# Start-up scheduling of the first batch's weight product: its PSUM place and the waits on the tensor and scalar engines around the bias table

A Trainium2 kernel in raw Bass, reviewed for correctness before it was run.

## The reference

~~~python
import numpy as np
import jax
import jax.numpy as jnp
def _softmax(x, axis=-1):
    return jax.nn.softmax(x, axis=axis)
def _gelu(x):
    return jax.nn.gelu(x, approximate=True)
def _silu(x):
    return jax.nn.silu(x)
def _sigmoid(x):
    return jax.nn.sigmoid(x)
def _layernorm(x, axis=-1, eps=1e-05):
    m = jnp.mean(x, axis=axis, keepdims=True)
    v = jnp.var(x, axis=axis, keepdims=True)
    return (x - m) / jnp.sqrt(v + eps)
def _scatter_add(tgt, idx, src, axis=0):
    return tgt.at[idx].add(src)
def _segment_sum(src, seg, n):
    return jax.ops.segment_sum(src, seg, n)
kernel_name = 'mk_cond_resid_d4_seqx_r2_5446cb'
def setup_inputs(seed: int=0):
    np.random.seed(seed)
    _w = jnp.asarray
    def _rec_inputs():
        import jax
        import jax.numpy as jnp
        _rk = jax.random.key(seed)
        x = -0.000125 + 0.9999 * jax.random.normal(jax.random.fold_in(_rk, 1), (32, 128, 2048), jnp.float32)
        _lenS = 128 - jax.random.randint(jax.random.fold_in(_rk, 7), (32,), 0, max(1, 128 // 4) + 1, jnp.int32)
        _lenS2 = 128 - jax.random.randint(jax.random.fold_in(_rk, 8), (32,), 0, max(1, 128 // 4) + 1, jnp.int32)
        cond_128 = 0.0061147 + 1.02565 * jax.random.normal(jax.random.fold_in(_rk, 11), (32, 128), jnp.float32)
        fside_S_0 = -0.022604 + 0.987366 * jax.random.normal(jax.random.fold_in(_rk, 12), (128,), jnp.float32)
        return (x, cond_128, fside_S_0)
    x, cond_128, fside_S_0 = _rec_inputs()
    def _L0_cond_setup():
        import jax, jax.numpy as jnp
        import numpy as np
        from jax import lax
        N, C_IN, L = (32, 128, 2048)
        C_OUT, K, GROUPS = (128, 9, 4)
        C_DIM, PAD, STRIDE = (128, 4, 1)
        key = jax.random.key(seed)
        k1, k2, k3, k4, k5 = jax.random.split(key, 5)
        x = jax.random.normal(k1, (N, C_IN, L), dtype=jnp.float32)
        c = jax.random.normal(k2, (N, C_DIM), dtype=jnp.float32)
        weight = jax.random.normal(k3, (C_OUT, C_IN // GROUPS, K), dtype=jnp.float32)
        c_weight = jax.random.normal(k4, (C_OUT, C_DIM), dtype=jnp.float32)
        bias = jax.random.normal(k5, (C_OUT,), dtype=jnp.float32)
        return {'x': x, 'c': c, 'weight': weight, 'c_weight': c_weight, 'bias': bias}
    _L0_cond_all = _L0_cond_setup()
    _L0_cond_in = {k: v for k, v in _L0_cond_all.items() if k in ('weight', 'c_weight')}
    del _L0_cond_all
    def _L1_cond_setup():
        import jax, jax.numpy as jnp
        import numpy as np
        K = 8
        T = 1.0
        D_EMBD = 128
        IN_C = 128
        OUT_C = 128
        BS = 32
        H = 2048
        HID = 128
        key = jax.random.key(seed)
        ks = jax.random.split(key, 10)
        s = lambda fan_in: 1.0 / np.sqrt(fan_in)
        return {'x': jax.random.normal(ks[0], (BS, IN_C, H), dtype=jnp.float32), 'embedding': jax.random.normal(ks[1], (BS, D_EMBD), dtype=jnp.float32), 'W0': jax.random.normal(ks[2], (D_EMBD, HID), dtype=jnp.float32) * s(D_EMBD), 'b0': jnp.zeros((HID,), dtype=jnp.float32), 'W1': jax.random.normal(ks[3], (HID, HID), dtype=jnp.float32) * s(HID), 'b1': jnp.zeros((HID,), dtype=jnp.float32), 'W2': jax.random.normal(ks[4], (HID, K), dtype=jnp.float32) * s(HID), 'b2': jnp.zeros((K,), dtype=jnp.float32), 'weight': jax.random.normal(ks[5], (K, OUT_C, IN_C, 1), dtype=jnp.float32) * s(IN_C), 'bias_k': jax.random.normal(ks[6], (K, OUT_C), dtype=jnp.float32) * 0.1}
    _L1_cond_all = _L1_cond_setup()
    _L1_cond_in = {k: v for k, v in _L1_cond_all.items() if k in ('W0', 'b0', 'W1', 'b1', 'W2', 'b2', 'weight', 'bias_k')}
    del _L1_cond_all
    def _L2_cond_setup():
        import jax, jax.numpy as jnp
        import numpy as np
        K = 8
        T = 1.0
        D_EMBD = 128
        IN_C = 128
        OUT_C = 128
        BS = 32
        H = 2048
        HID = 128
        key = jax.random.key(seed)
        ks = jax.random.split(key, 10)
        s = lambda fan_in: 1.0 / np.sqrt(fan_in)
        return {'x': jax.random.normal(ks[0], (BS, IN_C, H), dtype=jnp.float32), 'embedding': jax.random.normal(ks[1], (BS, D_EMBD), dtype=jnp.float32), 'W0': jax.random.normal(ks[2], (D_EMBD, HID), dtype=jnp.float32) * s(D_EMBD), 'b0': jnp.zeros((HID,), dtype=jnp.float32), 'W1': jax.random.normal(ks[3], (HID, HID), dtype=jnp.float32) * s(HID), 'b1': jnp.zeros((HID,), dtype=jnp.float32), 'W2': jax.random.normal(ks[4], (HID, K), dtype=jnp.float32) * s(HID), 'b2': jnp.zeros((K,), dtype=jnp.float32), 'weight': jax.random.normal(ks[5], (K, OUT_C, IN_C, 1), dtype=jnp.float32) * s(IN_C), 'bias_k': jax.random.normal(ks[6], (K, OUT_C), dtype=jnp.float32) * 0.1}
    _L2_cond_all = _L2_cond_setup()
    _L2_cond_in = {k: v for k, v in _L2_cond_all.items() if k in ('W0', 'b0', 'W1', 'b1', 'W2', 'b2', 'weight', 'bias_k')}
    del _L2_cond_all
    def _L3_cond_setup():
        import jax, jax.numpy as jnp
        import numpy as np
        from jax import lax
        N, C_IN, L = (32, 128, 2048)
        C_OUT, K, GROUPS = (128, 9, 4)
        C_DIM, PAD, STRIDE = (128, 4, 1)
        key = jax.random.key(seed)
        k1, k2, k3, k4, k5 = jax.random.split(key, 5)
        x = jax.random.normal(k1, (N, C_IN, L), dtype=jnp.float32)
        c = jax.random.normal(k2, (N, C_DIM), dtype=jnp.float32)
        weight = jax.random.normal(k3, (C_OUT, C_IN // GROUPS, K), dtype=jnp.float32)
        c_weight = jax.random.normal(k4, (C_OUT, C_DIM), dtype=jnp.float32)
        bias = jax.random.normal(k5, (C_OUT,), dtype=jnp.float32)
        return {'x': x, 'c': c, 'weight': weight, 'c_weight': c_weight, 'bias': bias}
    _L3_cond_all = _L3_cond_setup()
    _L3_cond_in = {k: v for k, v in _L3_cond_all.items() if k in ('weight', 'c_weight')}
    del _L3_cond_all
    return {'x': x, 'cond_128': cond_128, 'fside_S_0': fside_S_0, 'L0_cond_weight': _L0_cond_in['weight'], 'L0_cond_c_weight': _L0_cond_in['c_weight'], 'L1_cond_W0': _L1_cond_in['W0'], 'L1_cond_b0': _L1_cond_in['b0'], 'L1_cond_W1': _L1_cond_in['W1'], 'L1_cond_b1': _L1_cond_in['b1'], 'L1_cond_W2': _L1_cond_in['W2'], 'L1_cond_b2': _L1_cond_in['b2'], 'L1_cond_weight': _L1_cond_in['weight'], 'L1_cond_bias_k': _L1_cond_in['bias_k'], 'L2_cond_W0': _L2_cond_in['W0'], 'L2_cond_b0': _L2_cond_in['b0'], 'L2_cond_W1': _L2_cond_in['W1'], 'L2_cond_b1': _L2_cond_in['b1'], 'L2_cond_W2': _L2_cond_in['W2'], 'L2_cond_b2': _L2_cond_in['b2'], 'L2_cond_weight': _L2_cond_in['weight'], 'L2_cond_bias_k': _L2_cond_in['bias_k'], 'L3_cond_weight': _L3_cond_in['weight'], 'L3_cond_c_weight': _L3_cond_in['c_weight']}
def reference(x, cond_128, fside_S_0, L0_cond_weight, L0_cond_c_weight, L1_cond_W0, L1_cond_b0, L1_cond_W1, L1_cond_b1, L1_cond_W2, L1_cond_b2, L1_cond_weight, L1_cond_bias_k, L2_cond_W0, L2_cond_b0, L2_cond_W1, L2_cond_b1, L2_cond_W2, L2_cond_b2, L2_cond_weight, L2_cond_bias_k, L3_cond_weight, L3_cond_c_weight):
    import jax
    import jax.numpy as jnp
    def _L0_cond_ref(x, c, weight, c_weight, bias):
        import jax, jax.numpy as jnp
        import numpy as np
        from jax import lax
        N, C_IN, L = (32, 128, 2048)
        C_OUT, K, GROUPS = (128, 9, 4)
        C_DIM, PAD, STRIDE = (128, 4, 1)
        out = lax.conv_general_dilated(x, weight, window_strides=(STRIDE,), padding=[(PAD, PAD)], dimension_numbers=('NCH', 'OIH', 'NCH'), feature_group_count=GROUPS)
        ctx = jnp.einsum('nd,od->no', c, c_weight)
        out = out + ctx[:, :, None] + bias[None, :, None]
        return out
    def _L1_cond_ref(x, embedding, W0, b0, W1, b1, W2, b2, weight, bias_k):
        import jax, jax.numpy as jnp
        import numpy as np
        K = 8
        T = 1.0
        D_EMBD = 128
        IN_C = 128
        OUT_C = 128
        BS = 32
        H = 2048
        HID = 128
        h = jax.nn.gelu(embedding @ W0 + b0, approximate=False)
        h = jax.nn.gelu(h @ W1 + b1, approximate=False)
        att = jax.nn.softmax((h @ W2 + b2) / T, axis=-1)
        agg_w = jnp.einsum('bk,koi->boi', att, weight[..., 0])
        agg_b = att @ bias_k
        out = jnp.einsum('boi,bih->boh', agg_w, x) + agg_b[:, :, None]
        return out
    def _L2_cond_ref(x, embedding, W0, b0, W1, b1, W2, b2, weight, bias_k):
        import jax, jax.numpy as jnp
        import numpy as np
        K = 8
        T = 1.0
        D_EMBD = 128
        IN_C = 128
        OUT_C = 128
        BS = 32
        H = 2048
        HID = 128
        h = jax.nn.gelu(embedding @ W0 + b0, approximate=False)
        h = jax.nn.gelu(h @ W1 + b1, approximate=False)
        att = jax.nn.softmax((h @ W2 + b2) / T, axis=-1)
        agg_w = jnp.einsum('bk,koi->boi', att, weight[..., 0])
        agg_b = att @ bias_k
        out = jnp.einsum('boi,bih->boh', agg_w, x) + agg_b[:, :, None]
        return out
    def _L3_cond_ref(x, c, weight, c_weight, bias):
        import jax, jax.numpy as jnp
        import numpy as np
        from jax import lax
        N, C_IN, L = (32, 128, 2048)
        C_OUT, K, GROUPS = (128, 9, 4)
        C_DIM, PAD, STRIDE = (128, 4, 1)
        out = lax.conv_general_dilated(x, weight, window_strides=(STRIDE,), padding=[(PAD, PAD)], dimension_numbers=('NCH', 'OIH', 'NCH'), feature_group_count=GROUPS)
        ctx = jnp.einsum('nd,od->no', c, c_weight)
        out = out + ctx[:, :, None] + bias[None, :, None]
        return out
    x = x + _L0_cond_ref(x, cond_128, L0_cond_weight, L0_cond_c_weight, fside_S_0)
    x = x + _L1_cond_ref(x, cond_128, L1_cond_W0, L1_cond_b0, L1_cond_W1, L1_cond_b1, L1_cond_W2, L1_cond_b2, L1_cond_weight, L1_cond_bias_k)
    x = x + _L2_cond_ref(x, cond_128, L2_cond_W0, L2_cond_b0, L2_cond_W1, L2_cond_b1, L2_cond_W2, L2_cond_b2, L2_cond_weight, L2_cond_bias_k)
    x = x + _L3_cond_ref(x, cond_128, L3_cond_weight, L3_cond_c_weight, fside_S_0)
    return x
_drawn_inputs = setup_inputs
def setup_inputs(seed=0):
    import zlib
    import numpy as np
    out = dict(_drawn_inputs(seed))
    spreads = {'L1_cond_b0': (0.0, 0.699),
     'L1_cond_b1': (0.0, 0.491),
     'L1_cond_b2': (0.0, 0.386),
     'L2_cond_b0': (0.0, 0.746),
     'L2_cond_b1': (0.0, 0.38),
     'L2_cond_b2': (0.0, 0.436)}
    factors = {'L1_cond_bias_k': 38.07, 'L2_cond_bias_k': 40.526}
    for name, (base, spread) in spreads.items():
        noise = np.random.default_rng([zlib.crc32(name.encode()), seed]).standard_normal(out[name].shape)
        drawn = base * np.exp(spread * noise) if base else spread * noise
        out[name] = jnp.asarray(drawn.astype(out[name].dtype))
    for name, factor in factors.items():
        out[name] = (out[name] * factor).astype(out[name].dtype)
    return out
~~~

## The kernel before

This version passed the check below.

Parts that the change does not touch are left out, as marked.

~~~python
from contextlib import ExitStack
import concourse.bass as bass
from concourse import mybir
F32 = mybir.dt.float32
F32R = mybir.dt.float32r
ALU = mybir.AluOpType
ACT = mybir.ActivationFunctionType
AX = mybir.AxisListType
N, C, L = 32, 128, 2048
G = 4
GC = C // G
TAPS, PAD = 9, 4
PH = C // GC
S = L // PH
SHIFTS = TAPS + PH - 1
TURNS = 3 * SHIFTS
K = 8
D = 128
DMA = 16
RELAY = G * DMA
SQ = 32
RUNS = 4
ATT = 2 * K
BIAS = 2 * G + 1
MIXED = K + 2
PLANED = 2
def conditioned_residual_kernel(nc, x, cond, side, conv0_w, ctx0_w, mix1, mix2, conv3_w, ctx3_w, out):
    ctx = ExitStack()
    with ctx:
        def sb(name, shape, dt=F32):
            return ctx.enter_context(nc.sbuf_tensor(name, shape, dt))
        def sem(name):
            return ctx.enter_context(nc.semaphore(name))
# ... lines 34 to 91 left out
        ps = ctx.enter_context(nc.psum_tensor("ps", [C, 8, 512], F32))
        conv_w_in = [sem(f"conv_w_in{l}") for l in range(2)]
        ctx_w_in = [sem(f"ctx_w_in{l}") for l in range(2)]
        cond_arrived = sem("cond_arrived")
        columns_done = sem("columns_done")
        zeros_done = sem("zeros_done")
        hidden_w_in = [sem(f"hidden_w_in{m}") for m in range(2)]
        key_w_in = sem("key_w_in")
        key_b_in = sem("key_b_in")
        bias_k_in = sem("bias_k_in")
        mix1_arrived = sem("mix1_arrived")
        mix2_arrived = sem("mix2_arrived")
        ident_step = sem("ident_step")
        fold_done = sem("fold_done")
        of_group_done = sem("of_group_done")
        taps_zeroed = sem("taps_zeroed")
        taps_raw_step = [sem(f"taps_raw_step{l}") for l in range(2)]
        taps_hi_done = [sem(f"taps_hi_done{l}") for l in range(2)]
        taps_lo_done = [sem(f"taps_lo_done{l}") for l in range(2)]
        mlp_rows_in = sem("mlp_rows_in")
        condT_psum = sem("condT_psum")
        condT_done = sem("condT_done")
        ctxT_psum = sem("ctxT_psum")
        ctxT_done = sem("ctxT_done")
        ctx_psum = sem("ctx_psum")
        ctx_cols_done = sem("ctx_cols_done")
        gelu_tables = sem("gelu_tables")
        exp_tables = sem("exp_tables")
        bias_psum = sem("bias_psum")
        bias_tab_done = sem("bias_tab_done")
        hidden_psum = sem("hidden_psum")
        hidden_done = sem("hidden_done")
        logits_psum = sem("logits_psum")
        max_done = sem("max_done")
        exp_done = sem("exp_done")
        att_step = sem("att_step")
        spread_done = sem("spread_done")
        attT_psum = sem("attT_psum")
        attT_done = sem("attT_done")
        att_tab_psum = sem("att_tab_psum")
        att_tab_done = sem("att_tab_done")
        agg_psum = sem("agg_psum")
        agg_done = sem("agg_done")
        mixed_psum = sem("mixed_psum")
        mixed_step = sem("mixed_step")
        mix2T_psum = sem("mix2T_psum")
        mix2T_done = sem("mix2T_done")
        halo_done = sem("halo_done")
        x0_halves = [sem(f"x0_half{h}") for h in range(2)]
        x_loaded = [sem(f"x_loaded{i}") for i in range(2)]
        x_planed = sem("x_planed")
        x_hi_done = sem("x_hi_done")
        x_lo_done = sem("x_lo_done")
        conv0_done = sem("conv0_done")
        y_hi_done = sem("y_hi_done")
        y_lo_done = sem("y_lo_done")
        mats_step = sem("mats_step")
        prod_done = sem("prod_done")
        prod_summed = sem("prod_summed")
        prod_hi_done = sem("prod_hi_done")
        prod_lo_done = sem("prod_lo_done")
        mix_w_spread = [sem(f"mix_w_spread{i}") for i in range(2)]
        mix_done = sem("mix_done")
        z_hi_done = sem("z_hi_done")
        z_lo_done = sem("z_lo_done")
        conv3_done = sem("conv3_done")
        out_act = sem("out_act")
        out_dve = sem("out_dve")
        out_relaid = sem("out_relaid")
        out_woven = sem("out_woven")
        upper_turned = sem("upper_turned")
        upper_runs = sem("upper_runs")
        upper_biased = sem("upper_biased")
        lower_relaid = sem("lower_relaid")
        lower_woven = sem("lower_woven")
        last_conv_done = [sem(f"last_conv_done{h}") for h in range(2)]
        last_evac = [sem(f"last_evac{h}") for h in range(2)]
        last_turned = [sem(f"last_turned{h}") for h in range(2)]
        last_runs = [sem(f"last_runs{h}") for h in range(2)]
        last_biased = [sem(f"last_biased{h}") for h in range(2)]
        out_stored = [sem(f"out_stored{i}") for i in range(2)]
        block = ctx.enter_context(nc.Block())
        def wait(eng, s, value):
            if not isinstance(value, int) or value > 0:
                eng.wait_ge(s, value)
        class Step:
            def __init__(self, half, parity):
                self.half, self.parity, self.i = half, parity, 2 * half + parity
            def has(self, d):
                return not isinstance(self.half, int) or 0 <= self.i + d < N
            def at(self, i):
                return isinstance(self.half, int) and self.i == i
            def par(self, d):
                return (self.parity + d) % 2
            def pair(self, d):
                return self.half + (self.parity + d) // 2
        LOOP = (2, (N - 4) // 2)
        ALL = [Step(i // 2, i % 2) for i in range(N + 1)]
        def bank(t, d):
            return G * t.par(d)
        def prod_at(t, d):
            if t.at(-d):
                return ps[:, 7:8, 384:512]
            if t.at(1 - d):
                return ps[:, 0:1, 0:C]
            return ps[:, bank(t, d - 1):bank(t, d - 1) + G, 0:C]
        def planes(buf, s):
            return buf[:, PH * s.start:PH * s.stop].rearrange("c (s p) -> c p s", p=PH)
        def half(h):
            return slice(h * S // 2, (h + 1) * S // 2)
        z_last = (x_hi[0], x_lo[0])
        def z_home(t, d):
            return z_last if t.at(N - 1 - d) else (z_hi, z_lo)
        HALF = S // 2
        upper_mid = x_in[0][:, 0:2 * S].rearrange("c (g s) -> c g s", g=2)
        upper_out = x_in[0][:, 2 * S:4 * S].rearrange("c (g s) -> c g s", g=2)
        last_mid = x_in[1][:, :].rearrange("c (h g s) -> c h g s", h=2, g=G)
        last_out = x_planes[:, :, :].rearrange("c p s -> c (p s)").rearrange("c (h g s) -> c h g s", h=2, g=G)
        def blocks(mid):
            return mid.rearrange("c (p o b) -> c b o p", p=PH, o=SQ // PH)
        def columns_of(mid):
            return mid.rearrange("c (p r j) -> c j p r", p=PH, r=SQ)
        def positions(run):
            return run.rearrange("c (j s p) -> c j p s", s=SQ, p=PH)
        def last_bank(h):
            return G * (1 - h)
        def phase_columns(w, l, p):
            view = w[l][:, p:p + TAPS, :]
            return view[:, :, GC * p:GC * p + GC] if l == 0 else view[:, :, p:C:PH]
        def rows(r):
            return slice(GC * r, GC * r + GC)
        @block.sync
        def _(sp):
            def load_x(t, d):
                b = t.i + d
                if isinstance(b, int) and b - 2 < PLANED:
                    wait(sp, x_lo_done, b - 1)
                else:
                    sp.wait_ge(x_planed, b - 1 - PLANED)
                sp.dma_start(x_in[t.par(d)][:, :], x[b]).then_inc(x_loaded[t.par(d)], DMA)
            def relay_out(t, d):
                b = t.i + d
                sp.wait_ge(out_act, 2 * (b + 1))
                sp.wait_ge(out_dve, 2 * (b + 1))
                wait(sp, out_woven, b)
                for g in range(G):
                    sp.dma_start(out_planes[rows(g), :, :], out_taps[:, g, :])\
                      .then_inc(out_relaid, DMA)
            def store(t, d):
                b = t.i + d
                sp.wait_ge(out_woven, b + 1)
                sp.dma_start(out[b], out_sb[t.par(d)][:, :]).then_inc(out_stored[t.par(d)], DMA)
            def spread_mix_w(t, d):
                b = t.i + d
                sp.wait_ge(prod_hi_done, b + 1)
                sp.wait_ge(prod_lo_done, b + 1)
                wait(sp, mix_done, PH * (b - 1))
                for p in range(PH):
                    sp.dma_start(mix_w[t.par(d)][rows(p), :, :, :].rearrange("o g h z -> o g (h z)").bitcast(F32),
                                 prod[:, :, :].rearrange("m h z -> m (h z)").bitcast(F32))\
                      .then_inc(mix_w_spread[t.par(d)], DMA)
            def one(t):
                if t.has(-2):
                    relay_out(t, -2)
                if t.has(3):
                    load_x(t, 3)
                if t.at(2):
                    spread_mix_w(t, 0)
                if t.has(-2):
                    store(t, -2)
                if t.has(1) and not t.at(1):
                    spread_mix_w(t, 1)
            for h in range(2):
                sp.dma_start(x_in[0][:, h * L // 2:(h + 1) * L // 2], x[0, :, h * L // 2:(h + 1) * L // 2])\
                  .then_inc(x0_halves[h], DMA)
            for l, m in enumerate((mix1, mix2)):
                sp.dma_start(mlp_w[l][0], m[0]).then_inc(hidden_w_in[0], DMA)
            sp.dma_start(mlp_rows[4:5, :], side.rearrange("(a c) -> a c", a=1)).then_inc(mlp_rows_in, DMA)
            for l, m in enumerate((mix1, mix2)):
                sp.dma_start(mlp_w[l][1], m[2]).then_inc(hidden_w_in[1], DMA)
            for l, w in enumerate((ctx0_w, ctx3_w)):
                sp.dma_start(ctx_in[l], w).then_inc(ctx_w_in[l], DMA)
            sp.dma_start(conv_in[1], conv3_w).then_inc(conv_w_in[1], DMA)
            sp.dma_start(mix2_in, mix2[6].rearrange("k o i -> o k i")).then_inc(mix2_arrived, DMA)
            sp.dma_start(mix1_w[:, :, :], mix1[6].rearrange("k o i -> o k i")).then_inc(mix1_arrived, DMA)
            sp.dma_start(x_in[1][:, :], x[1]).then_inc(x_loaded[1], DMA)
            zero = Step(0, 0)
            spread_mix_w(zero, 0)
            load_x(zero, 2)
            load_x(zero, 3)
            spread_mix_w(zero, 1)
            for t in ALL[1:N]:
                one(t)
            b = N - 2
            sp.wait_ge(out_act, 2 * (b + 1))
            sp.wait_ge(out_woven, b)
            for g in range(2):
                sp.dma_start(out_planes[rows(g), :, :], out_taps[:, g, :]).then_inc(lower_relaid, DMA)
            sp.wait_ge(upper_biased, 2)
            sp.dma_start(out[b, 2 * GC:C].rearrange("(g o) (i x) -> (o i) g x", g=2, i=RUNS), upper_out)\
              .then_inc(out_stored[0], DMA)
            for h in range(2):
                for g in range(G):
# ... lines 295 to 358 left out
        HALOS = 6
        @block.scalar
        def _(act):
# ... lines 362 to 378 left out
            def high_z(t):
                b = t.i
                if t.at(0):
                    act.wait_ge(bias_tab_done, 3)
                for h in range(2):
                    act.wait_ge(mix_done, PH * b + 2 * h + 2)
                    k = bank(t, 0) + 2 * h
                    act.activation(z_home(t, 0)[0][:, 2 * h:2 * h + 2, 1:S + 1], ps[:, k:k + 2, :], ACT.Identity,
                                   bias=bias_tab[:, b, 2 * G:BIAS]).then_inc(z_hi_done, 1)
            def evac_out(t, d):
                b = t.i + d
                wait(act, out_relaid, RELAY * b)
                for g in range(2):
                    act.wait_ge(conv3_done, G * b + g + 1)
                    act.activation(out_taps[:, g, :], ps[:, bank(t, d) + g, :], ACT.Identity,
                                   bias=bias_tab[:, b, G + g:G + g + 1]).then_inc(out_act, 1)
            def taps_high(l, p):
                act.wait_ge(taps_zeroed, 4 * (l + 1))
                act.wait_ge(taps_raw_step[l], 2)
                act.activation(phase_columns(taps_hi, l, p), taps_raw[l][:, :, :], ACT.Copy)\
                   .then_inc(taps_hi_done[l], 1)
            def gelus(m):
                act.wait_ge(hidden_psum, m + 1)
                for l in range(2):
                    act.activation(hid[l][m], ps[:, 6, 64 + 32 * (2 * m + l):96 + 32 * (2 * m + l)], ACT.Gelu,
                                   bias=mlp_b[l][m]).then_inc(hidden_done, 1)
            def mix2_transposed(h):
                act.wait_ge(mix2T_psum, h + 1)
                act.activation(mix2_wT[:, 4 * h:4 * h + 4, :].rearrange("i k o -> i (k o)"), ps[:, 4 + h, :],
                               ACT.Copy).then_inc(mix2T_done, 1)
            def one(t):
                if t.has(0):
                    high_y(t)
                if t.has(1):
                    high_x(t, 1)
                if t.at(N - 1):
                    high_z(t)
                    evac_out(t, -1)
                else:
                    evac_out(t, -1)
                    high_z(t)
            def bias_runs(buf, b, g, done):
                act.activation(buf, buf, ACT.Identity, bias=bias_tab[:, b, G + g:G + g + 1]).then_inc(done, 1)
            def evac_last(h):
                for g in range(2, G):
                    act.wait_ge(last_conv_done[h], g + 1)
                    act.activation(out_taps[:, g, half(h)], ps[:, last_bank(h) + g, 0:HALF], ACT.Identity,
                                   bias=bias_tab[:, N - 1, G + g:G + g + 1]).then_inc(last_evac[h], 1)
            def bias_last(h):
                for g in range(2):
                    act.wait_ge(last_runs[h], g + 1)
                    bias_runs(last_out[:, h, g, :], N - 1, g, last_biased[h])
            def weave_lower(h):
                if h == 0:
                    act.wait_ge(lower_relaid, 2 * DMA)
                    act.wait_ge(out_stored[0], DMA * (N // 2 - 1))
                o = out_sb[0][0:2 * GC, h * L // 2:(h + 1) * L // 2]
                act.activation(o.rearrange("c (s p) -> c p s", p=PH), out_planes[0:2 * GC, :, half(h)], ACT.Copy)\
                   .then_inc(lower_woven, 1)
                act.wait_ge(lower_woven, h + 1)
                act.dma_start(out[N - 2, 0:2 * GC, h * L // 2:(h + 1) * L // 2], o).then_inc(out_stored[0], DMA)
            def product_out(t, d):
                act.wait_ge(prod_lo_done, t.i + d)
                act.wait_ge(prod_done, G * (t.i + d + 1))
                act.activation(prod_sum[:, :], prod_at(t, d)[:, 0, :], ACT.Copy).then_inc(prod_summed, 1)
            act.dma_start(conv_in[0], conv0_w).then_inc(conv_w_in[0], DMA)
            act.dma_start(cond_in, cond).then_inc(cond_arrived, DMA)
            for l, m in enumerate((mix1, mix2)):
                for n in range(2):
                    act.dma_start(mlp_rows[2 * l + n:2 * l + n + 1, :], m[1 + 2 * n].rearrange("(a c) -> a c", a=1))\
                       .then_inc(mlp_rows_in, DMA)
            act.wait_ge(ident_step, 3)
            act.activation(soft[0:1, 40:41], ones[0:1, 0:1], ACT.Gelu).then_inc(gelu_tables, 1)
            for p in range(3):
                taps_high(0, p)
            act.wait_ge(condT_psum, 2)
            act.activation(mlp_col[:, :], ps[:, 6, 0:N + 5], ACT.Copy).then_inc(condT_done, 1)
            taps_high(0, 3)
            gelus(0)
            gelus(1)
            act.activation(soft[0:1, 41:42], ones[0:1, 0:1], ACT.Exp).then_inc(exp_tables, 1)
            act.wait_ge(max_done, 2)
            for l in range(2):
                act.activation(att_exp[l], ps[0:N, 6, 192 + K * l:192 + K * l + K], ACT.Exp,
                               bias=att_max[l], accum_out=att_sum[l]).then_inc(exp_done, 1)
            act.wait_ge(ctxT_psum, 2)
            for l in range(2):
                act.activation(ctxT[l], ps[:, 7, 128 * l:128 * l + 128], ACT.Copy).then_inc(ctxT_done, 1)
            mix2_transposed(0)
            act.wait_ge(attT_psum, 1)
            act.activation(attT_sb[:, :, :], ps[0:K, 6, 256:320].rearrange("k (l n) -> k l n", l=2), ACT.Copy)\
               .then_inc(attT_done, 1)
            high_x1(0)
            mix2_transposed(1)
            act.wait_ge(agg_psum, 1)
            act.activation(agg[:, :], ps[:, 6, 320:320 + N], ACT.Copy).then_inc(agg_done, 1)
            high_x1(1)
            act.wait_ge(bias_psum, 1)
            for l in range(2):
                act.activation(bias_tab[:, :, G * l:G * l + G],
                               ps[:, 7, 128 * l:128 * l + 128].rearrange("c (g n) -> c n g", g=G), ACT.Copy)\
                   .then_inc(bias_tab_done, 1)
            for p in range(PH):
                taps_high(1, p)
            zero = Step(0, 0)
            act.wait_ge(mixed_psum, 1)
            act.activation(bias_tab[:, 0:N, 2 * G], ps[:, 5, 0:N], ACT.Copy).then_inc(bias_tab_done, 1)
            high_y(zero)
            high_z(zero)
            product_out(zero, 1)
            for t in ALL[1:N]:
                one(t)
            evac_last(0)
            for g in range(2):
                act.wait_ge(upper_runs, g + 1)
                bias_runs(upper_out[:, g, :], N - 2, 2 + g, upper_biased)
            bias_last(0)
            weave_lower(0)
            evac_last(1)
            weave_lower(1)
            bias_last(1)
        @block.vector
        def _(dve):
            def low_x(t, d):
                b, p = t.i + d, t.par(d)
                dve.wait_ge(x_hi_done, b + 1)
                dve.tensor_tensor(out=x_lo[p][:, :, 1:S + 1], in0=x_planes[:, :, :],
                                  in1=x_hi[p][:, :, 1:S + 1].bitcast(F32), op=ALU.subtract).then_inc(x_lo_done, 1)
            def low_direct(b, s, p, done):
                last = dve.tensor_tensor(out=x_lo[b][:, p, 1 + s.start:1 + s.stop], in0=planes(x_in[b], s)[:, p, :],
                                         in1=x_hi[b][:, p, 1 + s.start:1 + s.stop].bitcast(F32), op=ALU.subtract)
                if done:
                    last.then_inc(x_lo_done, 1)
            def low_y(t):
                b = t.i
                for g in range(G):
                    dve.wait_ge(y_hi_done, G * b + g + 1)
                    dve.scalar_tensor_tensor(out=y_lo[:, g, :], in0=ps[:, bank(t, 0) + g, :],
                                             scalar=bias_tab[:, b, g:g + 1],
                                             in1=y_hi[:, g, :].bitcast(F32), op0=ALU.add, op1=ALU.subtract)\
                       .then_inc(y_lo_done, 1)
            def low_z(t):
                b = t.i
                for h in range(2):
                    dve.wait_ge(z_hi_done, 2 * b + h + 1)
                    k = bank(t, 0) + 2 * h
                    dve.scalar_tensor_tensor(out=z_home(t, 0)[1][:, 2 * h:2 * h + 2, 1:S + 1], in0=ps[:, k:k + 2, :],
                                             scalar=bias_tab[:, b, 2 * G:BIAS],
                                             in1=z_home(t, 0)[0][:, 2 * h:2 * h + 2, 1:S + 1].bitcast(F32),
                                             op0=ALU.add, op1=ALU.subtract).then_inc(z_lo_done, 1)
            def evac_out(t, d):
                b = t.i + d
                wait(dve, out_relaid, RELAY * b)
                for g in range(2, G):
                    dve.wait_ge(conv3_done, G * b + g + 1)
                    dve.tensor_scalar(out_taps[:, g, :], ps[:, bank(t, d) + g, :],
                                      bias_tab[:, b, G + g:G + g + 1], None, ALU.add).then_inc(out_dve, 1)
            def mix_matrices(t, d):
                b = t.i + d
                wait(dve, prod_done, G * b)
                for k in range(K):
                    if t.at(-d):
                        dve.wait_ge(mix2T_done, 1 + k // 4)
                    for l, (w, mat, acc) in enumerate(((mix1_w, mat1, acc1), (mix2_wT, mat2T, acc2))):
                        src, dst = (acc, mat) if k % 2 else (mat, acc)
                        if k:
                            dve.wait_ge(mats_step, 2 * K * b + 2 * (k - 1) + l + 1)
                        inputs = [w[:, k, :], (src if k else ident)[:, :]]
                        o = dst[:, :]
                        if l == 0 and k == K - 1:
                            inputs = [a.rearrange("m (g o) -> m g o", g=G) for a in inputs]
                            o = o.rearrange("m (o g) -> m g o", g=G)
                        dve.scalar_tensor_tensor(out=o, in0=inputs[0], scalar=att_tab[:, b, K * l + k:K * l + k + 1],
                                                 in1=inputs[1], op0=ALU.mult, op1=ALU.add).then_inc(mats_step, 1)
            def split_product(t, d):
                b = t.i + d
                dve.wait_ge(prod_done, G * (b + 1))
                wait(dve, mix_w_spread[t.par(d - 1)], RELAY * (t.pair(d - 1) + 1) if not (t.at(-d)) else 0)
                if not t.at(1 - d):
                    dve.tensor_reduce(out=prod_sum[:, :], in_=prod_at(t, d).rearrange("m r z -> m z r"), axis=AX.X,
                                      op=ALU.add).then_inc(prod_summed, 1)
                dve.wait_ge(prod_summed, b + 1)
                dve.tensor_copy(prod[:, 0, :], prod_sum[:, :]).then_inc(prod_hi_done, 1)
                dve.wait_ge(prod_hi_done, b + 1)
                dve.tensor_tensor(out=prod[:, 1, :], in0=prod_sum[:, :], in1=prod[:, 0, :].bitcast(F32),
                                  op=ALU.subtract)\
                   .then_inc(prod_lo_done, 1)
            def turn_taps(l):
                dve.wait_ge(conv_w_in[l], DMA)
                dve.transpose(taps_raw[l][:, :, :], conv_in[l].rearrange("o c t -> o t c")).then_inc(taps_raw_step[l], 1)
                dve.wait_ge(fold_done, 1)
                dve.wait_ge(taps_raw_step[l], 1)
                dve.tensor_tensor(out=taps_raw[l][:, PAD, :], in0=taps_raw[l][:, PAD, :], in1=fold[:, :], op=ALU.add)\
                   .then_inc(taps_raw_step[l], 1)
            def taps_low(l, p):
                dve.wait_ge(taps_hi_done[l], p + 1)
                dve.tensor_tensor(out=phase_columns(taps_lo, l, p), in0=taps_raw[l][:, :, :],
                                  in1=phase_columns(taps_hi, l, p).bitcast(F32), op=ALU.subtract)\
                   .then_inc(taps_lo_done[l], 1)
            def one(t):
                if t.has(1):
                    mix_matrices(t, 1)
                if t.has(0):
                    low_y(t)
                if t.has(1):
                    split_product(t, 1)
                if t.has(1):
                    low_x(t, 1)
# ... lines 587 to 667 left out
            split_product(zero, 0)
            dve.wait_ge(agg_done, 1)
            dve.tensor_tensor(out=mixed_terms, in0=agg[:, :].rearrange("c (a n) -> c a n", a=1).to_broadcast([C, K, N]),
                              in1=att_tab[:, :, K:2 * K].rearrange("c n k -> c k n"), op=ALU.mult).then_inc(mixed_step, 1)
# ... lines 672 to 675 left out
            low_direct(1, slice(0, S), slice(0, PH), True)
            dve.wait_ge(bias_tab_done, 3)
            low_y(zero)
            mix_matrices(zero, 1)
# ... lines 680 to 690 left out
        def _(pe):
# ... lines 692 to 766 left out
            MID = TURNS // 2
            def one(t):
# ... lines 769 to 774 left out
                if t.at(1):
# ... lines 776 to 778 left out
                    mix(t)
                    return
                mid = MID + 4 if t.at(2) else MID
                if t.has(-1):
                    conv3(t, -1, range(mid))
                if t.has(1):
                    product(t, 1)
                if t.at(N - 1):
                    mix(t)
                if t.has(-1):
                    conv3(t, -1, range(mid, TURNS))
                if t.has(0) and not t.at(N - 1):
                    mix(t)
            def mix2_transposes(h):
                pe.wait_ge(mix2_arrived, DMA)
                for k in range(4):
                    last = pe.transpose(ps[:, 4 + h, 128 * k:128 * k + 128], mix2_in[:, 4 * h + k, :], ident[:, :])
                last.then_inc(mix2T_psum, 1)
            def mixed_bias(k):
                if k == 0:
                    pe.wait_ge(mixed_step, 1)
                    pe.wait_ge(mix2T_done, 2)
                    pe.wait_ge(attT_done, 1)
                    pe.wait_ge(bias_k_in, 2 * DMA)
                w, a = (mix2_wT[:, k, :], mixed_terms[:, k, :]) if k < K else (bias_k[k - K], attT_sb[:, k - K, :])
                last = pe.matmul(ps[:, 5, 0:N], w, a, start=(k == 0), stop=(k == MIXED - 1))
                if k == MIXED - 1:
                    last.then_inc(mixed_psum, 1)
            def contexts():
                pe.wait_ge(ctxT_done, 2)
                for l in range(2):
                    last = pe.matmul(ps[:, 7, 256 + N * l:256 + N * l + N], ctxT[l], condT, start=True, stop=True)
                last.then_inc(ctx_psum, 1)
            def conv_biases():
                pe.wait_ge(ctx_cols_done, 2)
                pe.wait_ge(columns_done, 2)
                for l in range(2):
                    last = pe.matmul(ps[:, 7, 128 * l:128 * l + 128], columns[l],
                                     ctx_cols[l].rearrange("c g n -> c (g n)"), start=True, stop=True)
                last.then_inc(bias_psum, 1)
            def hidden(m):
                pe.wait_ge(hidden_w_in[m], 2 * DMA)
                if m == 0:
                    pe.wait_ge(condT_done, 1)
                else:
                    pe.wait_ge(hidden_done, 2)
                for l in range(2):
                    at = 64 + 32 * (2 * m + l)
                    last = pe.matmul(ps[:, 6, at:at + 32], mlp_w[l][m], condT if m == 0 else hid[l][0],
                                     start=True, stop=True)
                last.then_inc(hidden_psum, 1)
            def logits():
                pe.wait_ge(hidden_done, 4)
                pe.wait_ge(key_w_in, 2 * DMA)
                pe.wait_ge(key_b_in, 2 * DMA)
                for l in range(2):
                    o = ps[0:N, 6, 192 + K * l:192 + K * l + K]
                    pe.matmul(o, hid[l][1], key_w[l], start=True, stop=False)
                    last = pe.matmul(o, ones[0:1, 0:N], key_b[l], start=False, stop=True)
                last.then_inc(logits_psum, 1)
            def keep_busy(n):
                for i in range(n):
                    pe.matmul(ps[:, i % G, :], y_hi[:, 0, 0:C], y_hi[:, 0, :], start=True, stop=True)
            zero, first = Step(0, 0), Step(0, 1)
            pe.wait_ge(zeros_done, 1)
            keep_busy(12)
            pe.wait_ge(ident_step, 3)
            pe.wait_ge(cond_arrived, DMA)
            pe.transpose(ps[:, 6, 0:N], cond_in, ident[0:N, 0:N]).then_inc(condT_psum, 1)
            keep_busy(4)
            pe.wait_ge(mlp_rows_in, 5 * DMA)
            pe.transpose(ps[:, 6, N:N + 5], mlp_rows, ident[0:5, 0:5]).then_inc(condT_psum, 1)
            keep_busy(2)
            hidden(0)
            keep_busy(2)
            hidden(1)
            pe.wait_ge(taps_hi_done[0], PH)
            conv0(zero, range(3))
            logits()
            for l in range(2):
                pe.wait_ge(ctx_w_in[l], DMA)
                last = pe.transpose(ps[:, 7, 128 * l:128 * l + 128], ctx_in[l], ident[:, :])
            last.then_inc(ctxT_psum, 2)
            conv0(zero, range(3, 7))
            mix2_transposes(0)
            contexts()
            pe.wait_ge(att_step, 4)
            for l in range(2):
                last = pe.transpose(ps[0:K, 6, 256 + N * l:256 + N * l + N], att[l], ident[0:N, 0:N])
            last.then_inc(attT_psum, 1)
            conv0(zero, range(7, 8))
            pe.wait_ge(spread_done, 1)
            pe.wait_ge(mix2T_done, 1)
            pe.matmul(ps[:, 4, :], ones[0:N, :], spread[:, :, :].rearrange("n m k -> n (m k)"), start=True, stop=True)\
              .then_inc(att_tab_psum, 1)
            conv0(zero, range(8, 11))
            mix2_transposes(1)
            pe.wait_ge(attT_done, 1)
            pe.wait_ge(bias_k_in, 2 * DMA)
            pe.matmul(ps[:, 6, 320:320 + N], bias_k[0], attT_sb[:, 0, :], start=True, stop=True).then_inc(agg_psum, 1)
            conv0(zero, range(11, SHIFTS))
            pe.wait_ge(taps_lo_done[0], PH)
            conv0(zero, range(SHIFTS, 16))
            conv_biases()
            conv0(zero, range(16, 19))
            pe.wait_ge(bias_tab_done, 2)
            product(zero, 0)
            conv0(zero, range(19, 21))
            for k in range(MIXED // 2):
                mixed_bias(k)
            conv0(zero, range(21, 2 * SHIFTS))
            for k in range(MIXED // 2, MIXED):
                mixed_bias(k)
            conv0(zero, range(2 * SHIFTS, TURNS))
            pe.wait_ge(bias_tab_done, 3)
            pe.wait_ge(prod_summed, 1)
            conv0(first, range(14))
            mix(zero)
            conv0(first, range(14, TURNS))
            product(zero, 1)
            for t in ALL[1:2 * LOOP[0]]:
                one(t)
            with pe.Fori(LOOP[0], LOOP[1]) as half:
                one(Step(half, 0))
                one(Step(half, 1))
            for t in ALL[2 * LOOP[1]:N]:
                one(t)
            for h in range(2):
                last_conv(h)
_INS = ['x', 'cond_128', 'fside_S_0', 'L0_cond_weight', 'L0_cond_c_weight',
        'L1_cond_W0', 'L1_cond_b0', 'L1_cond_W1', 'L1_cond_b1', 'L1_cond_W2', 'L1_cond_b2', 'L1_cond_weight',
        'L1_cond_bias_k', 'L2_cond_W0', 'L2_cond_b0', 'L2_cond_W1', 'L2_cond_b1', 'L2_cond_W2', 'L2_cond_b2',
        'L2_cond_weight', 'L2_cond_bias_k', 'L3_cond_weight', 'L3_cond_c_weight']
def kernel(**inputs):
    import numpy as _np
    import concourse.bacc as _bacc
    from concourse import mybir as _mybir
    from concourse.bass_utils import run_bass_kernel_spmd as _run
    nc = _bacc.Bacc("TRN2", target_bir_lowering=False, num_devices=1)
    arrays, a = {}, {}
    for name in _INS:
        v = _np.ascontiguousarray(inputs[name])
        if v.ndim == 4:
            v = v.reshape(v.shape[:3])
        arrays[f"in_{name}"] = v
        a[name] = nc.dram_tensor(f"in_{name}", v.shape, _mybir.dt.from_np(v.dtype), kind="ExternalInput").ap()
    out = nc.dram_tensor("out", (N, C, L), F32, kind="ExternalOutput").ap()
    mixes = [[a[f"L{l}_cond_{n}"] for n in ("W0", "b0", "W1", "b1", "W2", "b2", "weight", "bias_k")] for l in (1, 2)]
    conditioned_residual_kernel(nc, a['x'], a['cond_128'], a['fside_S_0'], a['L0_cond_weight'], a['L0_cond_c_weight'],
                                mixes[0], mixes[1], a['L3_cond_weight'], a['L3_cond_c_weight'], out)
    r = _run(nc, [arrays], core_ids=[0])
    return r.results[0]["out"]
~~~

## The change

The first batch's mix-matrix product shared PSUM bank 7 with the conv biases, so the tensor engine had to wait until the scalar engine had copied both bias blocks out. The product now goes to columns 384 to 511 of bank 6, whose last start-up reader is the copy of `agg`, so the tensor engine can start it once `agg_done` is set. The scalar engine takes its own wait on `bias_tab_done` before it first uses the bias table, because the product no longer carries that ordering.

~~~diff
--- before.py
+++ after.py
@@ -190,9 +190,9 @@
         def bank(t, d):
             return G * t.par(d)
         def prod_at(t, d):
             if t.at(-d):
-                return ps[:, 7:8, 384:512]
+                return ps[:, 6:7, 384:512]
             if t.at(1 - d):
                 return ps[:, 0:1, 0:C]
             return ps[:, bank(t, d - 1):bank(t, d - 1) + G, 0:C]
         def planes(buf, s):
@@ -482,8 +482,9 @@
                 taps_high(1, p)
             zero = Step(0, 0)
             act.wait_ge(mixed_psum, 1)
             act.activation(bias_tab[:, 0:N, 2 * G], ps[:, 5, 0:N], ACT.Copy).then_inc(bias_tab_done, 1)
+            act.wait_ge(bias_tab_done, 3)
             high_y(zero)
             high_z(zero)
             product_out(zero, 1)
             for t in ALL[1:N]:
@@ -880,9 +881,9 @@
             pe.wait_ge(taps_lo_done[0], PH)
             conv0(zero, range(SHIFTS, 16))
             conv_biases()
             conv0(zero, range(16, 19))
-            pe.wait_ge(bias_tab_done, 2)
+            pe.wait_ge(agg_done, 1)
             product(zero, 0)
             conv0(zero, range(19, 21))
             for k in range(MIXED // 2):
                 mixed_bias(k)
~~~

## The check

The check is the build for the chip, then a run in the instruction-level simulator with its race detector on. The run must end, and the outputs must be finite and agree with the reference within bounds. The ways it can end:

A. it passes
B. a data race: two accesses to the same memory (SBUF, PSUM or DRAM) that nothing orders, a PSUM bank conflict among them
C. a semaphore race: a wait that different increments can meet, or an increment or clear that is not ordered with a wait and can change what the wait sees
D. deadlock or hang: instructions wait on each other for ever, whether the build finds the cycle, the simulator stops, or the run times out
E. NaN or inf turns up in an output or on the way
F. wrong values: finite, but they differ from the reference by more than the check allows
G. a read of memory that was never written or still holds another tile's data, or an access out of bounds
H. the build refuses the kernel: no space, an operand or instruction that the hardware rules do not allow, or a check of the builder such as low-precision accumulation
I. the chip stops the program with an error

## The review, before the run

**Space in bank 6.** The visible users are the transposed conditions and rows (columns 0:37), `hidden` (64:192), `logits` (192:208), the transposed attention (256:320) and `agg` (320:352). Columns 384:512 are free. `product` and `split_product` must agree on the place. `split_product` goes through `prod_at`, and `zero` with d = 0 satisfies `t.at(-d)`, so the reduce reads `[C, 1, 128]` as before. The body of `product` is left out, but the helper exists for it.

**PSUM bank conflict, tensor engine against readers of bank 6.** The Trainium skill's PSUM page states that two engines on one bank and quadrant collide even at disjoint columns, so every reader of bank 6 must be finished.
- The scalar engine reads it in `mlp_col`, `gelus`, the `Exp` pair, `attT_sb` and `agg`. The `agg` copy is the last, and `pe.wait_ge(agg_done, 1)` covers it and everything earlier in that queue.
- The vector engine reads the logits for the maximum. This is ordered by `max_done`, then `exp_done`, then `pe.wait_ge(att_step, 4)`, which the tensor engine passes well before the product.

After the product, the vector engine's reduce reads bank 6. The tensor engine next writes banks 0 to 3 (`conv0(zero, ...)`) and bank 5 (`mixed_bias`). Banks 4 to 7 are written again only by `conv0(first, range(14))`, behind `pe.wait_ge(prod_summed, 1)`. The scalar engine is then on banks 7 and 5, not 6.

**Bank 7 without the old wait.** `conv_biases` writes columns 0:256 and the scalar engine copies them after `bias_psum`. The removed wait kept the tensor engine out of bank 7 during those copies. Its next write there is also in `conv0(first, ...)`, behind `pe.wait_ge(bias_tab_done, 3)`. The third increment follows the two bias copies in the scalar queue, so bank 7 is drained. Bank 5 is drained by the same value.

**Written bits.** A starting matmul clears the bits of its whole bank on the 32-partition quadrants it writes. No accumulation group is open in bank 6: the `agg` matmul is a complete group and its result is already copied out.

**Ordering that the old wait gave to others.** The new wait drops two things from what the product implies: `high_x1(1)` and the first two writes of `bias_tab`.
- `high_y(zero)` reads `bias_tab` on the engine that wrote it. The skill's VectorE page gives a case where an unwaited accumulator output on the scalar engine reads stale, so program order is not enough. The old order came through the tensor engine and `conv0_done`. The new `act.wait_ge(bias_tab_done, 3)` replaces it.
- `low_y(zero)` has its own `dve.wait_ge(bias_tab_done, 3)`. Later readers on both engines follow those waits.
- `x_hi[1]` feeds `low_direct(1, ...)`. Its guard is in the omitted vector lines and should be `x_hi_done`. The tensor engine reads `x_hi[1]` for `first` only after `bias_tab_done` reaches 3, which is later than `high_x1(1)`.
- `load_x(zero, 3)` overwrites `x_in[1]` only after `x_lo_done` reaches 2, so it follows `low_direct(1, ...)`.

**Counts and deadlock.** `bias_tab_done` gets two increments in the loop over `l` and one after `mixed_psum`, all from the scalar engine. The value 3 is reached exactly, and the new wait stands after all three. `mixed_psum` needs `mixed_step`, `mix2T_done` = 2, `attT_done` and `bias_k_in`, none of which needs `high_y`. `agg_done` is incremented before the old condition in the same queue, so the tensor engine waits for less than before. `mix2T_done` = 2, needed by the matrices, also precedes it. No cycle appears.

**Semaphore race.** `agg_done` has one increment and two waiters. `prod_summed` still alternates vector, scalar, vector, with `prod_lo_done` holding the scalar increment back.

**Numerics and shapes.** Operands, dtypes and accumulation order are unchanged. All 128 columns read are written by the product.

**Least trusted place.** The lost implied ordering of `high_x1(1)` towards the omitted vector-engine lines before `low_direct(1, ...)`. `taps_low(1, p)`, if it stands there, would cover it as well, since `taps_hi_done[1]` comes later in the scalar queue.

Chances: A 90%, B 5%, C 1%, D 1%, E 0.5%, F 1%, G 1%, H 0.3%, I 0.2%.

Forecast: A

## The result

The version passed the check. It also gave the right result on a Trainium2 chip.

## An earlier try

An earlier version of this change failed with a data race:

~~~text
RaceCondition: Single-core race (core 0)
READ(bias_tab) without proper synchronization with prior op WRITE(bias_tab) which is Activation instruction #28, but this READ is only synchronized with Activation instructions through #26.
Prior Instruction I-931 : ACT Activation wait:S[bias_psum]>=1 out=[dt.float32@bias_tab_set:[[288, 128], [9, 32], [1, 4]]] in=[dt.float32@ps_set+3584:[[4096, 128], [1, 32], [32, 4]], 0, 1, 0] func=ActivationFunctionType.Copy  update:S[bias_tab_done]++1
Current Instruction I-948 : ACT Activation wait:S[conv0_done]>=1 out=[dt.float32r@y_hi_set:[[2048, 128], [1, 512]]] in=[dt.float32@ps_set:[[4096, 128], [1, 512]], dt.float32@bias_tab_set:[[288, 128], [1, 1]], 1, 0] func=ActivationFunctionType.Identity  update:S[y_hi_done]++1
~~~

From that version to this one:

~~~diff
--- before.py
+++ after.py
@@ -477,18 +477,19 @@
             for l in range(2):
                 act.activation(bias_tab[:, :, G * l:G * l + G],
                                ps[:, 7, 128 * l:128 * l + 128].rearrange("c (g n) -> c n g", g=G), ACT.Copy)\
                    .then_inc(bias_tab_done, 1)
             for p in range(PH):
                 taps_high(1, p)
             zero = Step(0, 0)
             act.wait_ge(mixed_psum, 1)
             act.activation(bias_tab[:, 0:N, 2 * G], ps[:, 5, 0:N], ACT.Copy).then_inc(bias_tab_done, 1)
+            act.wait_ge(bias_tab_done, 3)
             high_y(zero)
             high_z(zero)
             product_out(zero, 1)
             for t in ALL[1:N]:
                 one(t)
             evac_last(0)
             for g in range(2):
                 act.wait_ge(upper_runs, g + 1)
                 bias_runs(upper_out[:, g, :], N - 2, 2 + g, upper_biased)
~~~

## Which parts matter

Each of these was run through the same check:

- the change without its part at lines 194 to 194 (from `return ps[:, 7:8, 384:512]`) of the kernel before: failed with a data race ("PsumBankConflict: PSUM bank conflict (core 0): PE WRITE(ps) and the earlier Activation READ(ps) both use PSUM bank 7, partitions 0-31, and nothing orders them: the earlier instruction is Activation instruction #29 and engine PE is only synchronized with Activation instructions through #26. Two engines may not access one 2048-byte PSUM bank within the same 32-partition quadrant at the same time, reads included and whether or not their bytes overlap (here partitions 0-127 on Activation and 0-127 on PE): the bank is one single-ported RAM per partition and t")
- the change without its part at lines 486 to 486 (from `high_y(zero)`) of the kernel before: failed with a data race ("RaceCondition: Single-core race (core 0) / READ(bias_tab) without proper synchronization with prior op WRITE(bias_tab) which is Activation instruction #28, but this READ is only synchronized with Activation instructions through #26. / Prior Instruction I-931 : ACT Activation wait:S[bias_psum]>=1 out=[dt.float32@bias_tab_set:[[288, 128], [9, 32], [1, 4]]] in=[dt.float32@ps_set+3584:[[4096, 128], [1, 32], [32, 4]], 0, 1, 0] func=ActivationFunctionType.Copy  update:S[bias_tab_done]++1")
- the change without its part at lines 884 to 884 (from `pe.wait_ge(bias_tab_done, 2)`) of the kernel before: passed the check

## Why

The change lets the tensor engine start the first product earlier. Three things must hold: the product's PSUM bank must be free at that moment, the banks it leaves must stay protected, and any ordering the old wait gave to other engines must be replaced.

**The product's bank.** `prod_at` now returns `ps[:, 6:7, 384:512]` for the first batch. The last scalar-engine read of bank 6 before the product is the copy into `agg`, which increments `agg_done`, and the tensor engine runs `pe.wait_ge(agg_done, 1)` before `product(zero, 0)`. Earlier scalar reads of bank 6 stand before it in the same queue. The logits' path through the vector engine is closed by `pe.wait_ge(att_step, 4)`, although the vector lines behind that semaphore are left out.

The earlier start needs the move. With the place left at bank 7 and the wait already `agg_done`, the run failed with a PSUM bank conflict: the tensor engine was ordered only through Activation instruction #26, and nothing ordered it after #29, which reads bank 7. The scalar copies read columns 0:256 of that bank and the product used 384:512. The message says that disjoint bytes do not help.

**The banks afterwards.** The vector engine's reduce reads bank 6. The next batch's convolution has bank base 4, so it covers banks 4 to 7, and `conv0(first, range(14))` stands behind `pe.wait_ge(bias_tab_done, 3)` and `pe.wait_ge(prod_summed, 1)`. The first closes the bias copies out of bank 7 and the copy out of bank 5; the second closes the reduce. Both waits were there before; the second now serves bank 6 as it served bank 7.

**The ordering given to others.** Before, the tensor engine waited for `bias_tab_done` = 2, so a later `conv0_done` also told the scalar engine that its two bias copies were complete. With `agg_done`, `conv0_done` carries less. The earlier try shows it: `high_y` waits for `conv0_done`, but the read of `bias_tab` is synchronized only through #26, and the write of columns 0 to 3 is #28. Writer and reader are both on the scalar engine, and program order did not count.

A wait for 3 already stood in `high_z` under `if t.at(0):`, but `high_z(zero)` comes after `high_y(zero)`, too late for the first reads. The new `act.wait_ge(bias_tab_done, 3)` stands before both. All three increments precede it in the scalar queue, and `mixed_psum`, on which the third rests, needs nothing from `high_y`, so it cannot block itself. Removing that line alone brought the same race back.

**What was not needed for correctness.** Restoring the old tensor-engine wait, with the new place and the new scalar wait kept, also passed. The `agg_done` wait is the relaxation that made the other two edits necessary.

**Not settled.** No time is shown, so the gain is not run. The move alone, with neither wait changed, is not run. The product with no tensor-engine wait at all is not run. The bodies of `product` and `high_x1` are left out. That `low_direct(1, ...)` is ordered after `high_x1(1)` follows only from the pass.

## On a chip

A right result on a Trainium2 chip is shown, so the values held there in that run. One right run does not prove the ordering for every timing: the Trainium skill's PSUM page says colliding reads can return wrong data near the edge of the overlap even without the error. The claim that nothing collides therefore rests on the code's waits and the race detector; speed on the chip rests on nothing shown.

## The review in hindsight

The forecast was right. The deciding step was asking what the old wait had given to engines other than the one that waited: "The old order came through the tensor engine and `conv0_done`. The new `act.wait_ge(bias_tab_done, 3)` replaces it." The earlier try and the run without that line confirm the mechanism exactly, down to the `conv0_done` wait on the failing read.

The bank argument was also sound. The review identified the `agg` copy as the last reader of bank 6 and looked for the next write to bank 7. The run with the product left in bank 7 shows that the earlier wait needs the new place, while the run with the old wait shows that the new place does not need the earlier wait; the review did not say so outright.

One further point was available: `high_z` already had a wait for `bias_tab_done` of 3, placed after the first reads in `high_y`. Naming it would have shown why an apparently guarded table still needed the new line. The place it trusted least, `high_x1(1)` towards the omitted vector lines, raised no report.

## What to carry to other kernels

When a wait is weakened or moved to an earlier semaphore, list everything it implied for other engines that later wait on the waiting engine's own semaphores. A table written and read on one engine can lose its ordering this way, because the detector did not accept program order on the scalar engine. Check that an existing wait stands before the first read and not only before a later one. When a PSUM result starts earlier, check the whole bank for unfinished reads and writes by other engines, since disjoint columns of one quadrant still conflict.
